# A change to a kernel

A Trainium2 kernel in raw Bass. Each change is traced through the code before it is run; then its result is given, and at the end why.

## The inputs

From the reference program:

~~~python
kernel_name = 'mk_flamingo_gated_d1_seqx_r8_ec5a22'
~~~

The reference program's inputs, by name, type and shape:

~~~text
x: float32 [8, 128, 512]
ctx_4096: float32 [8, 128, 512]
pos_BxS2: int32 [8, 128]
mask_BxSxS2_ik0: int32 [8, 128, 128]
g_xattn: float32 [1]
g_ffn: float32 [1]
L0_xattn_Wq: float32 [512, 4096]
L0_xattn_Wk: float32 [512, 1024]
L0_xattn_Wv: float32 [512, 1024]
L0_xattn_Wo: float32 [4096, 512]
L0_ffn_gate_w: float32 [513, 3]
L0_ffn_gate_b: float32 [3]
L0_ffn_w1: float32 [3, 512, 512]
L0_ffn_b1: float32 [3, 512]
L0_ffn_w2: float32 [3, 512, 512]
L0_ffn_b2: float32 [3, 512]
~~~

## The kernel

This version passes the check below. Parts that the changes do not touch are left out, as marked.

~~~python
from contextlib import ExitStack
import concourse.bass as bass
from concourse import mybir
ALU = mybir.AluOpType
ACT = mybir.ActivationFunctionType
AX = mybir.AxisListType
F32 = mybir.dt.float32
F32R = mybir.dt.float32r
I32 = mybir.dt.int32
P = 128
B = 8
E = 512
EC = E // P
H, KVH, D = 32, 8, 128
HG = H // KVH
GH = KVH // HG
HALF = D // 2
MAX_POS = 512
NX = 3
VISION = int(P * 0.3)
ROOT_SCALE = float(D) ** -0.25
MASKED = -2.0 ** 100
LN_EPS = 1e-5
UNITS = KVH * B
NROW = 4
NW = 4
NKV = 4
NST = 5
BH = B // 2
LAG_S, LAG_P, LAG_Y = 5, 6, 7
TILE_ORDER = "VVVVV" + "KKVKKKV" * 2 + "KKKV" * 2 + "VVVVV"
TILES_A = 27
VALUES_IN = (2, 3, 4, 5, 6)
VALUES_AT = (3, 4, 5, 6, 7)
KV_FIRST = 4
LAG_KV = 4
KV_AT = 3
FILL = LAG_S
BLANKS = 8
LN_AT = (7, 11, 13, 14)
X_AT = 19
PIECES = 2 * EC
W_PER = 2 * EC
W_B = 4 * EC
W_C = W_B + KVH * W_PER
Q_AT = 18
W_A = W_B + EC
AHEAD = 2
W_DVE = 2 * EC
EXPERT_ORDER = ((0, 0), (0, 1), (0, 2), (1, 0), (1, 1), (1, 2))
W_D = W_A + KVH * W_PER
W_END = W_C + len(EXPERT_ORDER) * EC
EXPERT_BLOCK = (0, 1, 4, 2, 3, 5)
NDENSE = 2
DENSE = [(b, e) for e in range(NX) for b in range(NDENSE)]
ITEMS = ([(slot, b) for slot in range(2) for b in range(NDENSE)] +
         [(1, b) for b in range(NDENSE, B)] + [(0, b) for b in range(NDENSE, B)])
CHOSEN = 2 * NDENSE
SLOT_EXPERTS = ((0, 1), (2, 1))
def build(nc, x, ctx_in, pos, mask, g_xattn, g_ffn, Wq, Wk, Wv, Wo, gate_w, gate_b, w1, b1, w2, b2,
          rope_rows, k_scratch, v_scratch, out):
    with ExitStack() as stack:
        def sb(name, shape, dt=F32):
            return stack.enter_context(nc.sbuf_tensor(name, shape, dt))
        def bank(name):
            return stack.enter_context(nc.psum_tensor(name, [P, 512], F32))
        def sem(name):
            return stack.enter_context(nc.semaphore(name))
# ... lines 69 to 103 left out
        sbanks = stack.enter_context(nc.psum_tensor("s", [P, 1024], F32))
# ... lines 105 to 111 left out
        def value_bank(n):
            return (ybank + [sbank, tbank])[n % 4] if n < 3 * BH else ybank[n % 2]
        def bank_user(n):
            return n - 4 if n < 3 * BH + 2 else n - 2
# ... lines 116 to 150 left out
        ratio_mm, tok0_in, route_mm, score_exp_in, score_exp = (
            sem("ratio_mm"), sem("tok0_in"), sem("route_mm"), sem("score_exp_in"), sem("score_exp"))
        route_step = sem("route_step")
# ... lines 154 to 162 left out
        def block_of(n, s):
            return big[:, n, s, :].rearrange("p (c n) -> p c n", c=EC)
# ... lines 165 to 169 left out
        def pair_at(j):
            return split[:, (2, 0)[j % 2], :, :]
# ... lines 172 to 174 left out
        def both(j):
            slot, b = ITEMS[j]
            if j < CHOSEN:
                return [dense_at[e][b] for e in SLOT_EXPERTS[slot]]
            return [[rows[:, NROW - 1, :], unread], [roped[:, :], rot[:, 0, :]]][j % 2]
        def turn_of(j):
            return (1, 0) if ITEMS[j][0] == 1 and j % 2 == 1 else (0, 1)
        rope4 = rope[:, :, :, :].rearrange("p c b t -> p (c b t)").rearrange("p (k n) -> p k n", n=E)
        b1row = [rope4[:, e, :] for e in range(NX)]
# ... lines 184 to 204 left out
        def w_target(n):
            if n < W_B:
                half, kind, c = n // (2 * EC), n // EC % 2, n % EC
                return ((wb, wa), (wa, wb))[half][kind][half], c
            kind, c = (n - W_B) // EC % 2, n % EC
            return (wa, wb)[kind][(n - W_B) // W_PER % 2], c
        def piece(s, k):
            half, c = k // EC, k % EC
            return cT[s][half][:, :, c, :]
        def staged(k):
            return (rows[:, k, :] if k < NROW else xacc[:, k - NROW, :]).rearrange("p (b t) -> p b t", b=BH)
        def heads(ap):
            return ap.rearrange("p (h k) -> p h k", h=HG)
        PASSES = ((0, 0), (0, 1), (1, 0))
        def project(pe, bank_, stationary, moving, ready=None):
            for c in range(EC):
                if ready is not None:
                    ready(c)
                for n, (s, m) in enumerate(PASSES):
                    mm = pe.matmul(bank_[:, :], stationary(s, c), moving(m, c),
                                   start=(c == 0 and n == 0), stop=(c == EC - 1 and n == 2))
            return mm
        def project_tile(pe, bank_, weights, h, source, half, ready=None):
            for c in range(EC):
                if ready is not None:
                    ready(c)
                for n, (s, m) in enumerate(PASSES):
                    mm = pe.matmul(bank_[:, :].rearrange("p (b t) -> p b t", b=BH),
                                   weights[s][:, c, h * P:(h + 1) * P],
                                   source[m][:, half * BH:(half + 1) * BH, c, :],
                                   start=(c == 0 and n == 0), stop=(c == EC - 1 and n == 2))
            return mm
        def q_lo_count(j, b, g):
            return j + (BH - (b - LAG_S) % BH)
        def groups(eng, unit):
            for b in range(B):
                unit(0, 0, b, b)
            with eng.Fori(1, KVH - 2, 2) as g:
                for par in (1, 0):
                    for b in range(B):
                        unit(g + (1 - par), par, b, B)
            for b in range(B):
                unit(KVH - 1, 1, b, B)
        def lagged(par, b, lag):
            return (par if b >= lag else 1 - par), (b - lag) % B
        def tile_a(m):
            keys = TILE_ORDER[m] == "K"
            n = TILE_ORDER[:m].count(TILE_ORDER[m])
            return keys, n // B, n % B, n
        def slot_a(m):
            slots = [k % NST for k in range(TILES_A)] + [0, 1, 2, 0, 0]
            return slots[m], slots[:m].count(slots[m])
        def stored_all(slot, until):
            return 16 * [slot_a(m)[0] for m in range(until)].count(slot)
        def staging(slot):
            if slot < 3:
                return split[:, slot, :, :]
            return kv[:, 2 * (slot - 3):2 * (slot - 2), :, :].rearrange("p n k d -> p n (k d)")
        def roped_k(n):
            return (roped, scores)[n % 2]
        def turned(n):
            return (rot, prob)[n % 2]
        def q_split(s, g_half, h):
            return big[:, 4 + g_half % 2, s, h * 512:(h + 1) * 512]
        def h_bank(hb):
            return qbank[hb] if hb < 2 else (sbank, tbank)[hb % 2]
        gate_bank = [pbank[0:8, :], obank[0:8, :]]
        gate_rows = [roped[0:8, :], unread[0:8, :]]
        def is_last(g, b):
            return isinstance(g, int) and g == KVH - 1
        def bcast(row, n):
            return row.rearrange("(a n) -> a n", a=1).to_broadcast([P, n])
        def store(sp, m):
            keys, half, k, n = tile_a(m)
            slot, _ = slot_a(m)
            sp.wait_ge((v_lo, k_lo)[keys], n + 1)
            if keys:
                dst = k_scratch[half * HG + k % HG, k // HG]
            else:
                dst = v_scratch[k, :, :, half * 512:(half + 1) * 512]
            sp.dma_start(dst, staging(slot).bitcast(F32)).then_inc(stored[slot], 16)
        def load_kv(sp, slot, g, b):
            sp.dma_start(kv[:, slot, 0:2, :].bitcast(F32), k_scratch[g, b // BH, :, :, b % BH * P:(b % BH + 1) * P]
                         ).then_inc(kv_in[slot], 16)
            sp.dma_start(kv[:, slot, 2:4, :].bitcast(F32), v_scratch[b, :, :, bass.ds(g * P, P)]
                         ).then_inc(kv_in[slot], 16)
        def expert_matrix(n):
            return EXPERT_ORDER[(n - W_C) // EC], (n - W_C) % EC
        def expert_chunk(n):
            (layer, e), k = expert_matrix(n)
            return (w1, w2)[layer][e, k * P:(k + 1) * P, :]
        def expert_target(n):
            at = EXPERT_BLOCK[(n - W_C) // EC]
            return [block_of(at, s) for s in range(2)], (n - W_C) % EC
        block = stack.enter_context(nc.Block())
        @block.sync
        def _(sp):
            def w_load(n, src):
                if n >= NW:
                    sp.wait_ge(w_lo, n - NW + 1)
                return sp.dma_start(wraw[:, n % NW, :], src)
            def c_load(k):
                sp.dma_start(staged(k), ctx_in[k // EC, k % EC].rearrange("p (b t) -> p b t", b=BH)
                             ).then_inc(c_in[k], 16)
# ... lines 309 to 346 left out
            def unit(g, par, b, past):
# ... lines 348 to 367 left out
                if past in VALUES_AT:
                    store(sp, TILES_A + VALUES_AT.index(past))
                if past == B and b == 0:
                    for k in range(NST):
                        sp.wait_ge(stored[k], stored_all(k, 4 * B))
# ... lines 373 to 397 left out
        def _(pe):
            def transpose4(bank_, src, done):
                for c in range(4):
                    mm = pe.transpose(bank_[:, c * P:(c + 1) * P], src(c), ident[:, :])
                mm.then_inc(done, 1)
            def row_transpose(t):
                pe.wait_ge(ln_row, t + 1)
                if t >= 2:
                    pe.wait_ge(row_lo, t - 1)
                else:
                    pe.wait_ge(rope_ok, 4)
                transpose4(trans[t % 2], lambda c: rows[:, t % NROW, c * P:(c + 1) * P], row_t)
            def rope_transpose(k):
                pe.wait_ge(rope_in[k // 2], 16 * BH)
                if k >= 2:
                    pe.wait_ge(rope_ok, k - 1)
                src = rope_rows_sb[k // 2]
                transpose4(rope_bank[k % 2], lambda c: src[:, 2 * (k % 2) + c // 2, c % 2 * P:(c % 2 + 1) * P], rope_t)
            def first_values():
                def part(c, b, s, m):
                    return pe.matmul(value_bank(b)[:, :], cT[s][0][:, b, c, :], wb[0][m][:, c, :],
                                     start=(c == 0 and (s, m) == (0, 0)), stop=(c == EC - 1 and (s, m) == (0, 1)))
                for c in range(EC - 1):
                    pe.wait_ge(w_hi, c + 1)
# ... lines 422 to 452 left out
            def value_tile(n):
                pe.wait_ge(v_lo, bank_user(n) + 1)
                project(pe, value_bank(n), lambda s, c: cT[s][n % B // BH][:, n % BH, c, :],
                        lambda s, c: wb[n // B][s][:, c, :]).then_inc(v_proj, 1)
            pe.wait_ge(blank_ok, 1)
            for n in range(BLANKS):
# ... lines 459 to 462 left out
            for m in range(BH, TILES_A):
                keys, half, k, n = tile_a(m)
                if keys:
# ... lines 466 to 474 left out
                    project_tile(pe, qbank[n % 2], wa[half], k % HG, [c[k // HG] for c in cT], 0,
                                 ready=(lambda c: pe.wait_ge(w_lo, EC + c + 1)) if n == 0 else None).then_inc(k_proj, 1)
                    if n == 0:
                        rope_transpose(2)
# ... lines 479 to 487 left out
            def unit(g, par, b, past):
                i = g * B + b
                def has(lag):
                    return past >= lag
                if has(LAG_S):
# ... lines 493 to 499 left out
                    score_products(bs)
                if has(LAG_P) and past != LAG_P:
                    transpose_probabilities(i - LAG_P, past)
                if b == 0:
# ... lines 504 to 519 left out
                if has(LAG_Y):
                    p3, b3 = lagged(par, b, LAG_Y)
                    pe.wait_ge(o_lo, i - LAG_Y + 1)
                    if b3 == 0:
                        pe.wait_ge(w_lo, g * W_PER + (W_B + W_PER))
                    if not (isinstance(g, int) and i - LAG_Y < 2):
                        pe.wait_ge(y_acc, i - LAG_Y - 1 + (b == 0))
                    output_product(p3, b3)
# ... lines 528 to 535 left out
            def score_products(bs):
                for h in range(HG):
                    q = [q_split(s, bs // BH, h)[:, bs % BH * P:(bs % BH + 1) * P] for s in range(2)]
                    pe.matmul(sbanks[:, 2 * h * P:(2 * h + 2) * P], q[0],
                              kv[:, bs % NKV, 0:2, :].rearrange("p m k -> p (m k)"), start=True, stop=False)
                    mm = pe.matmul(sbanks[:, 2 * h * P:(2 * h + 1) * P], q[1], kv[:, bs % NKV, 0, :],
                                   start=False, stop=True)
                mm.then_inc(s_done, 1)
            def transpose_probabilities(u, past):
                pe.wait_ge(p_norm, u + 1)
                if past >= LAG_P + 1:
                    pe.wait_ge(p_lo, u)
                transpose4(pbank, lambda c: prob[:, 1, c * P:(c + 1) * P], p_t)
            def output_product(p3, b3):
                project(pe, ybank[b3 % 2], lambda s, c: split[:, 2, s, c * P:(c + 1) * P],
                        lambda s, c: wb[p3][s][:, c, :]).then_inc(y_done, 1)
            def weighted_values(bs):
                for n, (s, m) in enumerate(PASSES):
                    mm = pe.matmul(obank[:, :], kv[:, bs % NKV, 2 + s, :], split[:, 1, m, :],
                                   start=(n == 0), stop=(n == 2))
                mm.then_inc(o_done, 1)
# ... lines 557 to 576 left out
            def h_transpose(hb):
                pe.wait_ge(h_row, hb + 1)
                if hb == 0:
                    pe.wait_ge(q_rot, UNITS)
                elif hb == 2:
                    pe.wait_ge(s_sum, UNITS)
                elif hb >= 4:
                    pe.wait_ge(h_lo, hb - 1)
                transpose4(h_bank(hb), lambda c: rows[:, hb % NROW, c * P:(c + 1) * P], h_t)
            def gate_products(hf):
                if hf == 0:
                    pe.wait_ge(gw_lo, 1)
                    pe.wait_ge(p_lo, UNITS)
                else:
                    pe.wait_ge(o_lo, UNITS)
                pe.wait_ge(h_lo, (hf + 1) * BH)
                for c in range(EC):
                    for m in range(2):
                        mm = pe.matmul(gate_bank[hf][:, :].rearrange("p (b t) -> p b t", b=BH), gws[:, c, :],
                                       xT[m][:, hf * BH:(hf + 1) * BH, c, :],
                                       start=(c == 0 and m == 0), stop=(c == EC - 1 and m == 1))
                mm.then_inc(gate_mm, 1)
            def dense(l, ready=None):
                b, e = DENSE[l]
                if b == 0:
                    pe.wait_ge(w_lo, W_C + (e + 1) * EC)
                if l < 2:
                    pe.wait_ge(h_lo, l + 1)
                else:
                    pe.wait_ge(d_z, l - 1)
                project(pe, qbank[l % 2], lambda a, c: xT[a][:, b, c, :], lambda a, c: w1_at[e][a][:, c, :],
                        ready=ready).then_inc(d_proj, 1)
            second_bank = [ybank[0], ybank[1], pbank, obank]
            def second_pick(j):
                slot, b = ITEMS[j]
                return pe.value_load(pick_row[0:1, 2 + slot, b:b + 1], min_val=2, max_val=5)
            def second_tile(j, n):
                if j == 0:
                    pe.wait_ge(w_lo, W_C + 5 * EC)
                if j == NDENSE:
                    pe.wait_ge(w_lo, W_END)
                pe.wait_ge(pair_lo, j + 1)
                if j < 2:
                    pe.wait_ge(y_acc, UNITS - 1 + j)
                elif j >= 4:
                    pe.wait_ge(f_acc, j - 3)
                project(pe, second_bank[j % 4], lambda a, c: pair_at(j)[:, a, c * P:(c + 1) * P],
                        lambda a, c: big[:, bass.ds(n, 1), a, c * 512:(c + 1) * 512].rearrange(
                            "p n k -> p (n k)")).then_inc(f2, 1)
            def last_second_tile(n):
                j = 2 * B - 1
                pe.wait_ge(pair_lo, j + 1)
                for hf in range(2):
                    pe.wait_ge(f_acc, j - 3 + hf)
                    to = (obank, ybank[0])[hf]
                    for c in range(EC):
                        w = [big[:, bass.ds(n, 1), m, c * 512 + hf * 256:c * 512 + (hf + 1) * 256].rearrange(
                            "p n k -> p (n k)") for m in range(2)]
                        for k, (a, m) in enumerate(PASSES):
                            mm = pe.matmul(to[:, 0:256], pair_at(j)[:, a, c * P:(c + 1) * P], w[m],
                                           start=(c == 0 and k == 0), stop=(c == EC - 1 and k == 2))
                    mm.then_inc((last_mm, f2)[hf], 1)
            def pair_first(j):
                slot, b = ITEMS[j]
                if j == CHOSEN:
                    pe.wait_ge(picks_ok, 1)
                    pe.wait_ge(h_lo, B)
                n = pe.value_load(pick_row[0:1, slot, b:b + 1], min_val=0, max_val=4)
                if j < CHOSEN + 2:
                    pe.wait_ge(d_z, len(DENSE) - 1 + j - CHOSEN)
                else:
                    pe.wait_ge(f_z, 2 * (j - CHOSEN - 1))
                project(pe, qbank[j % 2], lambda a, c: xT[a][:, b, c, :],
                        lambda a, c: big[:, bass.ds(n, 1), a, c * 512:(c + 1) * 512].rearrange(
                            "p n k -> p (n k)")).then_inc(f1, 1)
            def pair_transpose(j):
                pe.wait_ge(f_sel, j + 1)
                if j >= 1:
                    pe.wait_ge(pair_lo, j)
                transpose4(tbank, lambda c: both(j)[0][:, c * P:(c + 1) * P], f_t)
            def ratio_sums():
                pe.wait_ge(h_abs, B)
                pe.wait_ge(h_lo, B - 1)
                for k in range(2):
                    mm = pe.matmul(sbank[:, 64 + B * k:64 + B * (k + 1)], sel[:, k, :], absum[:, :],
                                   start=True, stop=True)
                mm.then_inc(ratio_mm, 1)
            def router(hf):
                if hf == 0:
                    pe.wait_ge(fold_ok, 1)
                pe.wait_ge(gate_in, hf + 1)
                pe.wait_ge(tok0_in, hf + 1)
                for b in range(hf * BH, (hf + 1) * BH):
                    pe.matmul(sbank[:, 4 * b:4 * b + 4], gate_rows[hf][:, b % BH * P:(b % BH + 1) * P],
                              fold[:, :], start=True, stop=True)
                if hf == 1:
                    pe.matmul(sbank[:, 4 * B:8 * B], sel[0:8, 1, :], tok0.rearrange("p b e -> p (b e)"),
                              start=True, stop=True).then_inc(route_mm, 1)
            groups(pe, unit)
            for b in range(5):
                drain_unit(b)
            dense(0)
            drain_unit(5)
            h_transpose(3)
            dense(1)
            drain_unit(6)
            h_transpose(4)
            h_transpose(5)
            dense(2)
            h_transpose(6)
            gate_products(0)
            h_transpose(7)
            dense(3)
            router(0)
            ratio_sums()
            gate_products(1)
            dense(4, ready=lambda c: router(1) if c == 2 else None)
            dense(5)
            pair_first(4)
            pair_transpose(0)
            n = second_pick(0)
            pair_first(5)
            pair_transpose(1)
            second_tile(0, n)
            n = second_pick(1)
            pair_transpose(2)
            second_tile(1, n)
            n = second_pick(2)
            pair_transpose(3)
            second_tile(2, n)
            n = second_pick(3)
            pair_transpose(4)
            second_tile(3, n)
            for j in range(CHOSEN + 2, 2 * B):
                n = second_pick(j - 2)
                pair_first(j)
                pair_transpose(j - 1)
                second_tile(j - 2, n)
            n = second_pick(2 * B - 2)
            pair_transpose(2 * B - 1)
            second_tile(2 * B - 2, n)
            last_second_tile(second_pick(2 * B - 1))
        @block.scalar
        def _(act):
            def w_split_hi(n, k, dst):
                act.wait_ge(w_in[k], (n // NW + 1) * 16)
                act.activation(dst, wraw[:, k, :], ACT.Copy).then_inc(w_hi, 1)
            def norm_row(which, b):
                if which == 0:
                    act.wait_ge(ln_nmr, 1)
                    if b < NROW:
                        act.wait_ge(c_lo, PIECES - NROW + b + 1)
                    else:
                        act.wait_ge(row_t, b - NROW + 1)
                else:
                    act.wait_ge(h_nmr, b + 1)
                    if b >= NROW:
                        act.wait_ge(h_t, b - NROW + 1)
                    else:
                        act.wait_ge(row_t, B)
                act.activation(rows[:, b % NROW, :], xacc[:, b, :], ACT.Identity, bias=nmr[:, which, b:b + 1],
                               scale=rstd[:, which, b:b + 1]).then_inc((ln_row, h_row)[which], 1)
            def row_hi_(t):
                act.wait_ge(row_t, t + 1)
                act.activation(xT[0][:, t, :, :].rearrange("p c t -> p (c t)"), trans[t % 2][:, :], ACT.Copy
                               ).then_inc(row_hi, 1)
            def c_hi_(k):
                act.wait_ge(c_in[k], 16)
                act.activation(piece(0, k), staged(k), ACT.Copy).then_inc(c_hi, 1)
            def tile_hi(m):
                keys, half, k, n = tile_a(m)
                slot, before = slot_a(m)
                if before:
                    act.wait_ge(stored[slot], 16 * before)
                if keys:
                    act.wait_ge(k_roped, n + 1)
                    act.activation(staging(slot)[:, 0, :], roped_k(n)[:, :], ACT.Copy).then_inc(u_hi, 1)
                else:
                    act.wait_ge(v_proj, n + 1)
                    act.activation(staging(slot)[:, 0, :], value_bank(n)[:, :], ACT.Copy).then_inc(u_hi, 1)
            def rope_copy(k):
                act.wait_ge(rope_t, k + 1)
                act.activation(rope[:, :, 2 * k:2 * k + 2, :],
                               rope_bank[k % 2][:, :].rearrange("p (b c t) -> p c b t", b=2, c=2), ACT.Copy,
                               scale=ROOT_SCALE).then_inc(rope_ok, 1)
            def w_hi_to(n):
                buf, c = w_target(n)
                w_split_hi(n, n % NW, buf[0][:, c, :])
            act.dma_start(wraw[:, 0, :], w_chunks[0]).then_inc(w_in[0], 16)
            act.wait_ge(c0_in, 16)
            act.activation(piece(0, 0)[:, 0:2, :], staged(0)[:, 0:2, :], ACT.Copy).then_inc(c0_half, 1)
            act.wait_ge(c_in[0], 16)
            act.activation(piece(0, 0)[:, 2:4, :], staged(0)[:, 2:4, :], ACT.Copy).then_inc(c_hi, 1)
            act.wait_ge(w_hi, 1)
            for k in range(1, EC):
# ... lines 772 to 778 left out
            for m in range(TILES_A):
# ... lines 780 to 794 left out
                if m == X_AT - 1:
                    norm_row(0, 0)
                    norm_row(0, 1)
                if m >= 1 and tile_a(m - 1)[0]:
                    tile_hi(m - 1)
                if not keys and m >= BH:
                    tile_hi(m)
                if 2 <= m < 2 + 2 * EC:
# ... lines 803 to 807 left out
            def unit(g, par, b, past):
                i = g * B + b
                def has(lag):
                    return past >= lag
# ... lines 812 to 816 left out
                if has(LAG_Y):
                    act.wait_ge(o_done, i - LAG_Y + 1)
                    if not (isinstance(g, int) and i - LAG_Y < 1):
                        act.wait_ge(y_done, i - LAG_Y)
                    act.activation(split[:, 2, 0, :], obank[:, :], ACT.Copy).then_inc(o_hi, 1)
                if b == 0 and past >= B:
                    act.wait_ge(y_done, g * B - B + 1)
                if b == EC:
                    if past >= B:
                        act.wait_ge(q_proj, g * B)
                    else:
                        act.wait_ge(k_proj, 2 * B)
                def weight_hi():
                    buf = wb[par] if b < EC else wa[1 - par]
                    act.wait_ge(w_in[b % NW], (g * 2 + ((W_A + b) // NW + 1)) * 16)
                    act.activation(buf[0][:, b % EC, :], wraw[:, b % NW, :], ACT.Copy).then_inc(w_hi, 1)
                if past > FILL:
                    weight_hi()
                if has(1):
                    _, bq = lagged(par, b, 1)
                    act.wait_ge(q_roped, i)
                    if past >= B:
                        act.wait_ge(s_done, s_done_before(i - 1, bq))
                    act.activation(q_split(0, bq // BH, bq % HG), roped[:, :], ACT.Copy).then_inc(q_hi, 1)
                if past <= FILL:
                    weight_hi()
                if has(LAG_P):
                    act.wait_ge(p_t, i - LAG_P + 1)
                    if past >= LAG_P + 1:
                        act.wait_ge(o_done, i - LAG_P)
                    act.activation(split[:, 1, 0, :], pbank[:, :], ACT.Copy).then_inc(p_hi, 1)
                if has(LAG_S):
                    exponentials(i - LAG_S, (b - LAG_S) % 2, past)
            def exponentials(u, turn, past):
                act.wait_ge(s_max, u + 1)
                if past >= LAG_S + 1:
                    act.wait_ge(p_norm, u)
                for h in range(HG):
                    a = act.activation(prob[:, 0, h * P:(h + 1) * P], scores[:, h * P:(h + 1) * P], ACT.Exp,
                                       bias=nmax[:, turn, h:h + 1], accum_out=psums[:, turn, h:h + 1])
                a.then_inc(s_exp, 1)
            def output_hi(u):
                act.wait_ge(o_done, u + 1)
                act.wait_ge(y_done, u)
                act.activation(split[:, 2, 0, :], obank[:, :], ACT.Copy).then_inc(o_hi, 1)
            def probability_hi(u):
                act.wait_ge(p_t, u + 1)
                act.wait_ge(o_done, u)
                act.activation(split[:, 1, 0, :], pbank[:, :], ACT.Copy).then_inc(p_hi, 1)
            def drain_unit(b):
                w_expert_hi(W_D + (0, 1, 2, 3, 5, 7)[b])
                if b == 0:
                    act.wait_ge(q_roped, UNITS)
                    act.wait_ge(s_done, s_done_before(UNITS - 1, B - 1))
                    act.activation(q_split(0, 1, HG - 1), roped[:, :], ACT.Copy).then_inc(q_hi, 1)
                if b < LAG_P:
                    probability_hi(UNITS + b - LAG_P)
            def s_done_before(t, bq):
                return t - bq % BH - BH + (bq == B - 1)
            def w_expert_hi(n):
                if n == W_C + EC:
                    act.wait_ge(q_proj, UNITS)
                if n == W_C + 2 * EC:
                    act.wait_ge(s_done, UNITS - BH)
                if n == W_C + 3 * EC:
                    act.wait_ge(y_done, UNITS - B)
                if n == W_C + 4 * EC:
                    act.wait_ge(y_done, UNITS)
                if n == W_C + 5 * EC:
                    act.wait_ge(s_done, UNITS)
                buf, k = expert_target(n)
                w_split_hi(n, n % NW, buf[0][:, k, :])
            def gate_copy(hf):
                act.wait_ge(gate_mm, hf + 1)
                act.activation(gate_rows[hf], gate_bank[hf], ACT.Copy).then_inc(gate_in, 1)
            def sum_abs(hb):
                if hb >= 1:
                    act.wait_ge(h_abs, hb)
                act.wait_ge(h_row, hb + 1)
                act.activation(unread, rows[:, hb % NROW, :], ACT.Abs, accum_out=absum[:, hb:hb + 1]
                               ).then_inc(h_abs, 1)
            def h_hi_(hb):
                act.wait_ge(h_t, hb + 1)
                act.activation(xT[0][:, hb, :, :].rearrange("p c t -> p (c t)"), h_bank(hb)[:, :], ACT.Copy
                               ).then_inc(h_hi, 1)
            def dense_act(l):
                b, e = DENSE[l]
                act.wait_ge(d_z, l + 1)
                act.activation(dense_at[e][b], dense_at[e][b], (ACT.Tanh, ACT.Gelu, ACT.Silu)[e]).then_inc(d_fn, 1)
            def pair_act(j):
                for n, which in enumerate(turn_of(j)):
                    e = SLOT_EXPERTS[ITEMS[j][0]][which]
                    act.wait_ge(f_z, 2 * (j - CHOSEN) + n + 1)
                    act.activation(both(j)[which], both(j)[which], (ACT.Tanh, ACT.Gelu, ACT.Silu)[e]).then_inc(f_fn, 1)
            def pair_hi_(j):
                act.wait_ge(f_t, j + 1)
                if j >= 2:
                    act.wait_ge(f2, j - 1)
                else:
                    act.wait_ge(y_done, UNITS)
                act.activation(pair_at(j)[:, 0, :], tbank[:, :], ACT.Copy).then_inc(pair_hi, 1)
            groups(act, unit)
            output_hi(UNITS - 7)
            drain_unit(0)
            exponentials(UNITS - 5, 1, B)
            output_hi(UNITS - 6)
            drain_unit(1)
            exponentials(UNITS - 4, 0, B)
            output_hi(UNITS - 5)
            drain_unit(2)
            exponentials(UNITS - 3, 1, B)
            output_hi(UNITS - 4)
            norm_row(1, 0)
            drain_unit(3)
            sum_abs(0)
            exponentials(UNITS - 2, 0, B)
            output_hi(UNITS - 3)
            h_hi_(0)
            norm_row(1, 1)
            w_expert_hi(W_D + 4)
            drain_unit(4)
            sum_abs(1)
            exponentials(UNITS - 1, 1, B)
            norm_row(1, 2)
            output_hi(UNITS - 2)
            h_hi_(1)
            norm_row(1, 3)
            w_expert_hi(W_D + 6)
            drain_unit(5)
            norm_row(1, 4)
            output_hi(UNITS - 1)
            h_hi_(2)
            sum_abs(2)
            h_hi_(3)
            w_expert_hi(W_D + 8)
            sum_abs(3)
            norm_row(1, 5)
            norm_row(1, 6)
            w_expert_hi(W_D + 9)
            h_hi_(4)
            h_hi_(5)
            w_expert_hi(W_D + 10)
            sum_abs(4)
            dense_act(0)
            norm_row(1, 7)
            sum_abs(5)
            h_hi_(6)
            dense_act(1)
            w_expert_hi(W_D + 11)
            sum_abs(6)
            h_hi_(7)
            sum_abs(7)
            gate_copy(0)
            w_expert_hi(W_D + 12)
            gate_copy(1)
            act.wait_ge(score_exp_in, 1)
            act.activation(exps, logit, ACT.Exp).then_inc(score_exp, 1)
            dense_act(2)
            dense_act(3)
            w_expert_hi(W_D + 13)
            w_expert_hi(W_D + 14)
            dense_act(4)
            w_expert_hi(W_D + 15)
            dense_act(5)
            w_expert_hi(W_D + 16)
            pair_hi_(0)
            w_expert_hi(W_D + 17)
            pair_act(4)
            w_expert_hi(W_D + 18)
            pair_hi_(1)
            w_expert_hi(W_D + 19)
            pair_act(5)
            pair_hi_(2)
            pair_hi_(3)
            pair_hi_(4)
            for j in range(CHOSEN + 2, 2 * B):
                pair_hi_(j - 1)
                pair_act(j)
            pair_hi_(2 * B - 1)
            act.wait_ge(last_acc, 1)
            act.dma_start(out[B - 1][:, 0:256], xacc[:, B - 1, 0:256]).then_inc(out_done, 16)
        @block.gpsimd
        def _(pool):
            pool.dma_start(posi[:, :], pos).then_inc(pos_in, 16)
            pool.memset(gw[:, :, :], 0.0).then_inc(pool_const, 1)
            pool.memset(ident[:, :], 0.0).then_inc(ident_ok, 1)
            pool.wait_ge(ident_ok, 1)
            pool.affine_select(out=ident[:, :], in_=ident[:, :], compare_op=ALU.not_equal, fill=1.0, base=0,
                               pattern=[[-1, P]], channel_multiplier=1).then_inc(ident_ok, 1)
            pool.memset(mhalf[:, :], -0.5).then_inc(pool_const, 1)
            pool.memset(sel[:, :, :], 1.0).then_inc(pool_const, 1)
            pool.wait_ge(pool_const, 3)
            pool.affine_select(out=sel[:, 0, :], in_=sel[:, 0, :], compare_op=ALU.is_ge, fill=0.0, base=-VISION,
                               pattern=[[0, P]], channel_multiplier=1).then_inc(pool_const, 1)
            pool.affine_select(out=sel[:, 1, :], in_=sel[:, 1, :], compare_op=ALU.is_gt, fill=0.0, base=VISION,
                               pattern=[[0, P]], channel_multiplier=-1).then_inc(pool_const, 1)
            pool.affine_select(out=sel[:, 2, :], in_=sel[:, 2, :], compare_op=ALU.is_gt, fill=0.0, base=1,
                               pattern=[[0, P]], channel_multiplier=-1).then_inc(pool_const, 1)
            pool.wait_ge(pos_in, 16)
            pool.tensor_copy(posf[:, 0, :], posi[:, :]).then_inc(pos_step, 1)
            pool.wait_ge(pos_step, 1)
            pool.tensor_scalar(posf[:, 1, :], posf[:, 0, :], 0.0, float(MAX_POS), ALU.is_lt, ALU.mult
                              ).then_inc(pos_step, 1)
            pool.wait_ge(pos_step, 2)
            pool.tensor_tensor(posf[:, 2, :], posf[:, 0, :], posf[:, 1, :], ALU.add).then_inc(pos_step, 1)
            pool.wait_ge(pos_step, 3)
            pool.tensor_scalar(posi[:, :], posf[:, 2, :], 0.0, float(MAX_POS - 1), ALU.max, ALU.min
                              ).then_inc(pos_ok, 1)
            pool.wait_ge(pos_ok, 1)
            for b in range(B):
                pool.indirect_dma_start(rope_rows_sb[b // BH][:, b % BH, :], None, rope_rows[:, :],
                                        bass.IndirectOffsetOnAxis(ap=posi[:, b:b + 1], axis=0)
                                        ).then_inc(rope_in[b // BH], 16)
            def w_split_lo(n, buf, c):
                pool.wait_ge(w_hi, n + 1)
                pool.tensor_tensor(buf[1][:, c, :], wraw[:, n % NW, :], buf[0][:, c, :].bitcast(F32), ALU.subtract
                                   ).then_inc(w_lo, 1)
            def w_expert_lo(n):
                w_split_lo(n, *expert_target(n))
            def key_lo(m):
                _, _, _, n = tile_a(m)
                pool.wait_ge(u_hi, m + 1)
                x = staging(slot_a(m)[0])
                pool.tensor_tensor(x[:, 1, :], roped_k(n)[:, :], x[:, 0, :].bitcast(F32), ALU.subtract
                                  ).then_inc(k_lo, 1)
            pool.wait_ge(w_lo, W_DVE)
            for m in range(TILES_A):
                keys, half, k, n = tile_a(m)
                if keys:
                    pool.wait_ge(k_rot, n + 1)
                    if n >= 2:
                        pool.wait_ge(k_lo, n - 1)
                    pool.tensor_tensor(roped_k(n)[:, :], turned(n)[:, 0, :], turned(n)[:, 1, :], ALU.add
                                       ).then_inc(k_roped, 1)
                if m >= 1 and tile_a(m - 1)[0]:
                    key_lo(m - 1)
                if 2 <= m < 2 + 2 * EC:
                    w_split_lo(W_DVE + m - 2, *w_target(W_DVE + m - 2))
                if Q_AT <= m < Q_AT + EC:
                    w_split_lo(W_B + m - Q_AT, *w_target(W_B + m - Q_AT))
                if m == LN_AT[-1]:
                    pool.wait_ge(ln_var, 1)
                    pool.tensor_tensor(rstd[:, 0, :], rstd[:, 0, :], mhalf[:, :], ALU.pow).then_inc(ln_rstd, 1)
            def unit(g, par, b, past):
                i = g * B + b
                def has(lag):
                    return past >= lag
                def weight_lo():
                    buf = wb[par] if b < EC else wa[1 - par]
                    pool.wait_ge(w_hi, g * W_PER + (W_A + b + 1))
                    pool.tensor_tensor(buf[1][:, b % EC, :], wraw[:, b % NW, :],
                                       buf[0][:, b % EC, :].bitcast(F32), ALU.subtract).then_inc(w_lo, 1)
                if has(1):
# ... lines 1070 to 1082 left out
            def normalise(u, turn, past):
                pool.wait_ge(s_rec, u + 1)
                if past >= LAG_S + 1:
                    pool.wait_ge(p_t, u)
                pool.tensor_tensor(heads(prob[:, 1, :]), heads(prob[:, 0, :]),
                                   prec[:, turn, :].unsqueeze(2).to_broadcast([P, HG, P]), ALU.mult
                                   ).then_inc(p_norm, 1)
            def h_pow(hb):
                pool.wait_ge(h_var, hb + 1)
                pool.tensor_tensor(rstd[:, 1, hb:hb + 1], rstd[:, 1, hb:hb + 1], mhalf[:, 0:1], ALU.pow
                                   ).then_inc(h_rstd, 1)
# ... lines 1094 to 1127 left out
        def _(dve):
            def subtract_hi(dst, src, hi, done):
                dve.tensor_tensor(dst, src, hi.bitcast(F32), ALU.subtract).then_inc(done, 1)
            def row_lo_(t):
                dve.wait_ge(row_hi, t + 1)
                subtract_hi(xT[1][:, t, :, :].rearrange("p c t -> p (c t)"), trans[t % 2][:, :],
                            xT[0][:, t, :, :].rearrange("p c t -> p (c t)"), row_lo)
            def c_lo_(k):
                dve.wait_ge(c_hi, k + 1)
                subtract_hi(piece(1, k), staged(k), piece(0, k), c_lo)
            def value_lo(m):
                _, _, _, n = tile_a(m)
                dve.wait_ge(u_hi, m + 1)
                x = staging(slot_a(m)[0])
                subtract_hi(x[:, 1, :], value_bank(n)[:, :], x[:, 0, :], v_lo)
            def rotate(to, bank_, half, done, between=None):
                def table(k, a, z):
                    return rope[a:z, k, half * BH:(half + 1) * BH, :].rearrange("p b t -> p (b t)")
                dve.tensor_tensor(to[:, 0, :], bank_[:, :], table(0, 0, D), ALU.mult)
                dve.tensor_tensor(to[0:HALF, 1, :], bank_[HALF:D, :], table(1, HALF, D), ALU.mult)
                if between is not None:
                    between()
                dve.tensor_tensor(to[HALF:D, 1, :], bank_[0:HALF, :], table(1, 0, HALF), ALU.mult
                                  ).then_inc(done, 1)
            def w_lo_(n):
                buf, c = w_target(n)
                dve.wait_ge(w_hi, n + 1)
                subtract_hi(buf[1][:, c, :], wraw[:, n % NW, :], buf[0][:, c, :], w_lo)
# ... lines 1156 to 1171 left out
            for m in range(TILES_A):
                keys, half, k, n = tile_a(m)
                if keys:
# ... lines 1175 to 1184 left out
                    rotate(turned(n), qbank[n % 2], k // HG, k_rot)
                if m > BH and not tile_a(m - 1)[0]:
                    value_lo(m - 1)
                if m in LN_AT:
# ... lines 1189 to 1193 left out
                if m == LN_AT[-1]:
                    dve.wait_ge(ln_step, 2 * B)
                    dve.tensor_scalar(rstd[:, 0, :], mv[:, 0, :, 1], LN_EPS, None, ALU.add).then_inc(ln_var, 1)
                if m == X_AT - 2:
                    dve.wait_ge(ln_rstd, 1)
# ... lines 1199 to 1213 left out
            def unit(g, par, b, past):
                i = g * B + b
                def has(lag):
                    return past >= lag
# ... lines 1218 to 1237 left out
                if has(LAG_P):
                    probability_lo(i - LAG_P)
                if is_last(g, b) and b == B - 1:
                    dve.wait_ge(q_proj, UNITS)
                    dve.wait_ge(q_roped, UNITS - 1)
                    rotate(rot, qbank[b % 2], b // BH, q_rot, between=lambda: reciprocals(i - LAG_S, (b - LAG_S) % 2))
                else:
                    if has(LAG_S):
# ... lines 1246 to 1248 left out
            def output_lo(u):
                dve.wait_ge(o_hi, u + 1)
                subtract_hi(split[:, 2, 1, :], obank[:, :], split[:, 2, 0, :], o_lo)
            def probability_lo(u):
                dve.wait_ge(p_hi, u + 1)
                subtract_hi(split[:, 1, 1, :], pbank[:, :], split[:, 1, 0, :], p_lo)
            def mask_and_max(u, bs):
                dve.wait_ge(s_done, u + 1)
                dve.tensor_tensor(heads(scores[:, :]), score_parts[:, :, 1, :],
                                  limit[:, bs, :].unsqueeze(1).to_broadcast([P, HG, P]), ALU.add
                                  ).then_inc(s_part, 1)
                dve.wait_ge(s_part, u + 1)
                dve.tensor_tensor(heads(scores[:, :]), score_parts[:, :, 0, :], heads(scores[:, :]),
                                  ALU.add).then_inc(s_sum, 1)
                dve.wait_ge(s_sum, u + 1)
                dve.tensor_reduce(nmax[:, bs % 2, :], heads(scores[:, :]), AX.X, ALU.max, negate=True
                                  ).then_inc(s_max, 1)
            def reciprocals(u, turn):
                dve.wait_ge(s_exp, u + 1)
                dve.reciprocal(prec[:, turn, :], psums[:, turn, :]).then_inc(s_rec, 1)
            def add_output(u, b3):
                dve.wait_ge(y_done, u + 1)
                dve.scalar_tensor_tensor(out=xacc[:, b3, :], in0=ybank[b3 % 2][:, :], scalar=gates[:, 0:1],
                                         in1=xacc[:, b3, :], op0=ALU.mult, op1=ALU.add).then_inc(y_acc, 1)
            def h_lo_(hb):
                dve.wait_ge(h_hi, hb + 1)
                subtract_hi(xT[1][:, hb, :, :].rearrange("p c t -> p (c t)"), h_bank(hb)[:, :],
                            xT[0][:, hb, :, :].rearrange("p c t -> p (c t)"), h_lo)
            def h_stats(hb):
                dve.wait_ge(y_acc, UNITS - B + hb + 1)
                dve.bn_stats(bn[:, 1, hb, :], xacc[:, hb, :]).then_inc(h_step, 1)
                dve.wait_ge(h_step, 2 * hb + 1)
                dve.bn_aggr(mv[:, 1, hb, :], bn[:, 1, hb, :]).then_inc(h_step, 1)
                dve.wait_ge(h_step, 2 * hb + 2)
                dve.tensor_scalar(rstd[:, 1, hb:hb + 1], mv[:, 1, hb, 1:2], LN_EPS, None, ALU.add
                                  ).then_inc(h_var, 1)
            def h_neg_mean(hb):
                dve.wait_ge(h_rstd, hb + 1)
                dve.scalar_tensor_tensor(out=nmr[:, 1, hb:hb + 1], in0=mv[:, 1, hb, 0:1], scalar=-1.0,
                                         in1=rstd[:, 1, hb:hb + 1], op0=ALU.mult, op1=ALU.mult).then_inc(h_nmr, 1)
# ... lines 1289 to 1357 left out
            def first_token(hf):
                dve.wait_ge(gate_in, hf + 1)
                dve.tensor_tensor(tok0[:, hf * BH:(hf + 1) * BH, :],
                                  gate_rows[hf].rearrange("p (b t) -> p b t", t=P)[:, :, 0:1].to_broadcast([8, BH, 4]),
                                  fold[:, :].unsqueeze(1).to_broadcast([8, BH, 4]), ALU.mult).then_inc(tok0_in, 1)
# ... lines 1363 to 1366 left out
            def then(ins):
                ins.then_inc(route_step, 1)
                steps[0] += 1
            def settle():
                dve.wait_ge(route_step, steps[0])
            def tt(o, a, b_, op):
                then(dve.tensor_tensor(o, a, b_, op))
            def ts(o, a, s1, s2, op0, op1=ALU.bypass):
                then(dve.tensor_scalar(o, a, s1, s2, op0, op1) if s2 is not None
                     else dve.tensor_scalar(o, a, s1, None, op0))
            def over_e(ap, n):
                return ap.unsqueeze(2).to_broadcast([P, n, NX])
            def over_b(ap, n):
                return ap.unsqueeze(1).to_broadcast([P, n, NX])
            def flat(ap):
                return ap.rearrange("p t b e -> p (t b) e")
            def flat2(ap):
                return ap.rearrange("p t b -> p (t b)")
            dve.wait_ge(ratio_mm, 1)
            ts(text, sbank[:, 64:64 + B], 1.0 / ((P - VISION) * E), None, ALU.mult)
            ts(vision, sbank[:, 64 + B:64 + 2 * B], 1.0 / (VISION * E), 1e-8, ALU.mult, ALU.add)
            settle()
# ... lines 1389 to 1424 left out
            then(dve.tensor_copy(pick_row[:, 0, :], out_of[:, 0, :]))
            ts(pick_row[:, 2, :], out_of[:, 0, :], 2.0, None, ALU.add)
            dve.tensor_copy(masks[:, :, :], out_of[:, :, :]).then_inc(picks_ok, 1)
            settle()
# ... lines 1429 to 1441 left out
            def pair_select(j):
                slot, b = ITEMS[j]
                if j < CHOSEN:
                    dve.wait_ge(d_fn, DENSE.index((b, (1, 2)[slot])) + 1)
                else:
                    dve.wait_ge(f_fn, 2 * (j - CHOSEN) + 2)
                dve.copy_predicated(both(j)[0], masks[:, slot, b:b + 1].to_broadcast([P, 512]), both(j)[1]
                                    ).then_inc(f_sel, 1)
            def pair_lo_(j):
                dve.wait_ge(pair_hi, j + 1)
                subtract_hi(pair_at(j)[:, 1, :], tbank[:, :], pair_at(j)[:, 0, :], pair_lo)
            def ranked_weights():
                own = score[:, 0, :, :]
                tt(top, own[:, :, 0], own[:, :, 1], ALU.max)
                tt(spare, own[:, :, 0], own[:, :, 1], ALU.min)
                settle()
                tt(weight1, top, own[:, :, 2], ALU.max)
                tt(pair_inv, top, own[:, :, 2], ALU.min)
                settle()
                tt(weight2, spare, pair_inv, ALU.max)
                settle()
            def weight_sums():
                tt(top, weight1, weight2, ALU.add)
                tt(spare, ge[:, :, 0], ge[:, :, 2], ALU.mult)
                tt(pair_inv, out_of[:, 0, :], ge[:, :, 1], ALU.mult)
                settle()
                ts(top, top, 1e-8, None, ALU.add)
                tt(spare, spare, pair_inv, ALU.add)
                settle()
                then(dve.reciprocal(pair_inv, top))
                ts(text, spare, -1.0, 1.0, ALU.mult, ALU.add)
                settle()
            def slot_weights():
                ts(pair_inv, pair_inv, gates[:, 1:2], None, ALU.mult)
                settle()
                tt(weight1, weight1, pair_inv, ALU.mult)
                tt(weight2, weight2, pair_inv, ALU.mult)
                settle()
                tt(parts[:, 0, :], weight1, spare, ALU.mult)
                tt(parts[:, 1, :], weight2, spare, ALU.mult)
                tt(parts[:, 2, :], weight2, text, ALU.mult)
                tt(parts[:, 3, :], weight1, text, ALU.mult)
                settle()
                tt(weight[:, :, :], parts[:, 0:2, :], parts[:, 2:4, :], ALU.add)
                settle()
            def bias_weights():
                tt(parts[:, 0:2, :], weight[:, :, :], out_of[:, :, :], ALU.mult)
                tt(coef[:, :, 0], weight[:, 0, :], in_it[:, 0, :], ALU.mult)
                tt(coef[:, :, 2], weight[:, 1, :], in_it[:, 1, :], ALU.mult)
                settle()
                dve.tensor_tensor(coef[:, :, 1], parts[:, 0, :], parts[:, 1, :], ALU.add).then_inc(coef_ok, 1)
                dve.wait_ge(coef_ok, 1)
            def added(b):
                return ITEMS.index((1, b)) + 1
            def bias(n):
                b, e = n // NX, n % NX
                if n == 0:
                    dve.wait_ge(b2_in, 16 * NX)
                if e == 0:
                    dve.wait_ge(f_acc, added(b))
                else:
                    dve.wait_ge(f_bias, n)
                dve.scalar_tensor_tensor(out=xacc[:, b, :], in0=b2row[e], scalar=coef[:, b, e:e + 1],
                                         in1=xacc[:, b, :], op0=ALU.mult, op1=ALU.add).then_inc(f_bias, 1)
            def add_slot(j):
                slot, b = ITEMS[j]
                if slot == 1 and b < NDENSE:
                    dve.wait_ge(f_acc, b + 1)
                if slot == 0 and b >= NDENSE:
                    dve.wait_ge(f_bias, (b + 1) * NX)
                dve.wait_ge(f2, j + 1)
                dve.scalar_tensor_tensor(out=xacc[:, b, :], in0=(ybank[0], ybank[1], pbank, obank)[j % 4][:, :],
                                         scalar=weight[:, slot, b:b + 1], in1=xacc[:, b, :], op0=ALU.mult, op1=ALU.add
                                         ).then_inc(f_acc, 1)
            dense_z(4)
            pair_select(0)
            dense_z(5)
            pair_select(1)
            pair_add(4)
            pair_lo_(0)
            pair_select(2)
            pair_select(3)
            pair_add(5)
            pair_lo_(1)
            pair_select(4)
            pair_lo_(2)
            ranked_weights()
            weight_sums()
            slot_weights()
            pair_lo_(3)
            add_slot(0)
            bias_weights()
            pair_select(5)
            add_slot(1)
            add_slot(2)
            pair_lo_(4)
            add_slot(3)
            bias(0)
            bias(1)
            done = 2
            for j in range(CHOSEN + 2, 2 * B):
                later = 0 if j == 2 * B - 1 else 2 if B + 2 <= j < B + 6 else 1
                pair_add(j)
                pair_lo_(j - 1)
                if j < 2 * B - 1:
                    bias(done)
                    done += 1
                    if j < B + 2:
                        bias(done)
                        done += 1
                        later = 0
                pair_select(j)
                add_slot(j - 2)
                for n in range(done, done + later):
                    bias(n)
                done += later
            assert done == B * NX
            pair_lo_(2 * B - 1)
            add_slot(2 * B - 2)
            for hf in range(2):
                dve.wait_ge((last_mm, f2)[hf], (1, 2 * B)[hf])
                dve.wait_ge(f_bias, B * NX)
                at = slice(hf * 256, (hf + 1) * 256)
                dve.scalar_tensor_tensor(out=xacc[:, B - 1, at], in0=(obank, ybank[0])[hf][:, 0:256],
                                         scalar=weight[:, 0, B - 1:B], in1=xacc[:, B - 1, at],
                                         op0=ALU.mult, op1=ALU.add).then_inc((last_acc, f_acc)[hf], 1)
_INS = ["x", "ctx_4096", "pos_BxS2", "mask_BxSxS2_ik0", "g_xattn", "g_ffn", "L0_xattn_Wq", "L0_xattn_Wk",
        "L0_xattn_Wv", "L0_xattn_Wo", "L0_ffn_gate_w", "L0_ffn_gate_b", "L0_ffn_w1", "L0_ffn_b1",
        "L0_ffn_w2", "L0_ffn_b2"]
def kernel(**inputs):
    import numpy as np
    import concourse.bacc as bacc
    from concourse.bass_utils import run_bass_kernel_spmd as run
    nc = bacc.Bacc("TRN2", target_bir_lowering=False, num_devices=1)
    arrays, args = {}, []
    for name in _INS:
        if name == "ctx_4096":
            args.append(None)
            continue
        a = np.ascontiguousarray(inputs[name].T if name == "pos_BxS2" else inputs[name])
        arrays[f"in_{name}"] = a
        args.append(nc.dram_tensor(f"in_{name}", a.shape, mybir.dt.from_np(a.dtype), kind="ExternalInput").ap())
    freq = np.float32(1) / np.power(np.float32(10000.0), np.arange(0, D, 2, dtype=np.float32) / np.float32(D))
    angle = np.arange(MAX_POS, dtype=np.float32)[:, None] * freq[None, :]
    table = np.concatenate([np.cos(angle), np.cos(angle), np.sin(angle), -np.sin(angle)], axis=1)
    arrays["rope_rows"] = table
    context = np.ascontiguousarray(
        inputs["ctx_4096"].reshape(2, BH, P, EC, P).transpose(0, 3, 4, 1, 2)).reshape(2, EC, P, BH * P)
    arrays["ctx_t"] = context
    args[1] = nc.dram_tensor("ctx_t", context.shape, F32, kind="ExternalInput").ap()
    rope_rows = nc.dram_tensor("rope_rows", table.shape, F32, kind="ExternalInput").ap()
    k_scratch = nc.dram_tensor("k_scratch", (KVH, 2, P, 2, BH * P), F32, kind="Internal").ap()
    v_scratch = nc.dram_tensor("v_scratch", (B, P, 2, KVH * P), F32, kind="Internal").ap()
    out = nc.dram_tensor("out", (B, P, E), F32, kind="ExternalOutput").ap()
    build(nc, *args, rope_rows, k_scratch, v_scratch, out)
    r = run(nc, [arrays], core_ids=[0])
    return r.results[0]["out"]
~~~

## The check

Each version is built for the chip and then run in the instruction-level simulator with its race detector on. The run must end, and the outputs must be finite and agree with the reference within bounds. A version can fail by a data race, a semaphore race, a deadlock, NaN or inf, wrong values, a read of memory that it has not written, or a refusal by the build. The simulator fills memory that was never written with NaN and refuses most reads of bytes that still belong to an earlier tile.

## Change 1, to the kernel above

~~~diff
--- before.py
+++ after.py
@@ -687,8 +687,8 @@
             gate_products(0)
             h_transpose(7)
             dense(3)
+            ratio_sums()
             router(0)
-            ratio_sums()
             gate_products(1)
             dense(4, ready=lambda c: router(1) if c == 2 else None)
             dense(5)
@@ -903,8 +903,10 @@
                 b, e = DENSE[l]
                 act.wait_ge(d_z, l + 1)
                 act.activation(dense_at[e][b], dense_at[e][b], (ACT.Tanh, ACT.Gelu, ACT.Silu)[e]).then_inc(d_fn, 1)
-            def pair_act(j):
+            def pair_act(j, between=None):
                 for n, which in enumerate(turn_of(j)):
+                    if n == 1 and between is not None:
+                        between()
                     e = SLOT_EXPERTS[ITEMS[j][0]][which]
                     act.wait_ge(f_z, 2 * (j - CHOSEN) + n + 1)
                     act.activation(both(j)[which], both(j)[which], (ACT.Tanh, ACT.Gelu, ACT.Silu)[e]).then_inc(f_fn, 1)
@@ -985,8 +987,7 @@
             w_expert_hi(W_D + 18)
             pair_hi_(1)
             w_expert_hi(W_D + 19)
-            pair_act(5)
-            pair_hi_(2)
+            pair_act(5, between=lambda: pair_hi_(2))
             pair_hi_(3)
             pair_hi_(4)
             for j in range(CHOSEN + 2, 2 * B):
@@ -1527,8 +1528,8 @@
             pair_lo_(2)
             ranked_weights()
             weight_sums()
+            pair_lo_(3)
             slot_weights()
-            pair_lo_(3)
             add_slot(0)
             bias_weights()
             pair_select(5)
~~~

### Trace

1. Hunks in order.
   - PE: `ratio_sums()` now precedes `router(0)`. Touches `sbank` columns 64:80 and 0:16, `ratio_mm`, `h_abs`, `h_lo`, `gate_in`, `tok0_in`.
   - ACT: `pair_act` gains `between`, run before its second activation.
   - ACT: `pair_hi_(2)` moves between the two activations of `pair_act(5)`. Touches `roped`, `rot`, `tbank`, `split[:, 2]`, `f_z`, `f_fn`, `f_t`, `f2`, `pair_hi`.
   - DVE: `pair_lo_(3)` precedes `slot_weights()`. Touches `tbank`, `split[:, 0]`, `pair_lo`.

2. Can the earlier `ratio_sums` hang? It waits `h_abs` 8 and `h_lo` 7. ACT runs `h_hi_(7)`, then `sum_abs(7)`, then `gate_copy(0)`. `h_hi_(7)` needs `h_t` 8 from `h_transpose(7)`, issued on PE before `dense(3)`. None of these ACT steps needs `router(0)`. If `first_token(0)` stands before the last `h_lo_` on DVE, it needs only `gate_in` 1, from `gate_products(0)`, which is already issued. No cycle shows.

3. Are older contents of `sbank` still in use? `h_bank(6)` is `sbank`. `h_lo` 7 means `h_lo_(6)` has read it, and that read itself waited for `h_hi_(6)`. The wait `pe.wait_ge(h_lo, B - 1)` closes this for both writers. Every matmul here is a one-instruction group with `start=True`, so clearing written bits between the groups loses no sum.

4. Who reads `sbank` after `ratio_mm`? DVE does `dve.wait_ge(ratio_mm, 1)`, then `ts(text, sbank[:, 64:64 + B], ...)` and the `vision` read. Formerly PE issued router(0)'s four matmuls before the ratio matmuls, and matmuls complete in program order, so `ratio_mm` 1 also meant router(0) was finished. Now `ratio_mm` reaches 1 before router(0) begins its writes to `sbank[:, 0:16]`. Does anything else order those writes with the DVE reads?

5. router(0) waits for `fold_ok` 1, `gate_in` 1 and `tok0_in` 1. The last is incremented by `first_token(0)` on DVE. In the passing order, PE reached `ratio_sums` only after `tok0_in` 1, so `first_token(0)` had to precede DVE's `ratio_mm` wait, or that version would hang. `fold` is read by `first_token(0)`, so it also predates the ratio reads. Thus all three waits can be met before either ratio read. After `first_token(0)`, PE may start router(0) while DVE goes on to `text` and `vision`.

6. Could left-out DVE lines order them? A `first_token(1)` before the ratio reads would need `gate_products(1)`, behind router(0), and would order this pair. It would, however, release router(1) with `tok0_in` 2 before those reads, leaving router(1)'s four-column outputs in the same bank unordered with them in the passing kernel. Under a bank-level check that placement is excluded. `dense(3)` precedes router(0) and proves nothing about it. The left-out lines are not otherwise relied on.

7. The byte ranges are disjoint: 64:80 read, 0:16 written. The Trainium skill's PSUM page says that is no protection: TensorE writing and VectorE reading one bank and quadrant together is a collision even at disjoint columns. Both accesses span all 128 partitions of `sbank`. The access pair therefore conflicts.

8. Can `pair_hi_(2)` inside `pair_act(5)` hang? `turn_of(5)` is (1, 0). ACT waits `f_z` 3, activates, waits `f_t` 3 and `f2` 1, then waits `f_z` 4. `pair_transpose(2)` needs `f_sel` 3 and `pair_lo` 2. DVE issues `pair_select(2)`, `pair_select(3)`, `pair_add(5)`, `pair_lo_(1)`; the last needs only `pair_hi` 2, already given. `pair_add` is partly left out, but printed `f_fn` 4 is needed only by the later `pair_select(5)`. `f2` 1 needs `second_tile(0)`, whose last weight is `W_D + 19` or earlier, split before `pair_act(5)`. The buffers `split[:, 2]` and `roped`/`rot` are separate.

9. `pair_lo_(3)` earlier: it needs `pair_hi` 4, hence `f_t` 4 and `f2` 2. `second_tile(1)` has j below 4 and waits for no `f_acc`; `pair_transpose(3)` needs `pair_lo` 3 and `f_sel` 4, both earlier on DVE. `weight_sums` ends with `settle()`, so `slot_weights` still reads completed values. `split[:, 0]` is not one of its operands.

10. The ACT and DVE moves close. The PE swap removes the order between router(0)'s writes and DVE's ratio reads in `sbank`. The numbers themselves would likely stay right, so the forecast is a PSUM bank conflict reported as a race; the remaining doubt is whether disjoint columns in one bank are reported.

Verdict before the run: it fails with a data race (chance of passing: 30 in 100).

### Result

The version failed with a data race.

~~~text
PsumBankConflict: PSUM bank conflict (core 0): DVE READ(s) and the earlier PE WRITE(s) both use PSUM bank 2, partitions 0-31, and nothing orders them: the earlier instruction is PE instruction #3030 and engine DVE is only synchronized with PE instructions through #3026.
Prior Instruction I-3035 :  PE Matmult out=[dt.float32@s_set+12:[[1024, 128], [1, 4]]] in=[dt.float32@fold_set:[[4, 8], [1, 4]], dt.float32@roped_set+384:[[512, 8], [1, 128]]] start_tensor_calc=True stop_tensor_calc=True tile_size=(32, 128) tile_position=(0, 0) 
Current Instruction I-7874 : DVE TensorScalarPtr wait:S[ratio_mm]>=1 out=[dt.float32@scores_set:[[512, 128], [1, 8]]] in=[dt.float32@s_set+64:[[1024, 128], [1, 8]], 0.00002170138888888889] op0=AluOpType.mult reverse0=False op1=AluOpType.bypass reverse1=False apply_transpose=False is_tensor_scalar_addr=False is_scalar_tensor_tensor=False is_tensor_tensor_scan=False negate_second_output=False  update:S[route_step]++1
~~~

## Trying a fix

Steps 4 to 7 found it: router(0)'s I-3035, PE #3030, is unordered with DVE's `text` read I-7874, synchronized only through #3026. Router(0) must follow both ratio reads; their two `route_step` increments supply that order and keep `ratio_sums()` first.

~~~diff
--- before.py
+++ after.py
@@ -665,4 +665,5 @@
                 if hf == 0:
                     pe.wait_ge(fold_ok, 1)
+                    pe.wait_ge(route_step, 2)
                 pe.wait_ge(gate_in, hf + 1)
                 pe.wait_ge(tok0_in, hf + 1)
~~~

The wait holds all router(0) writes behind both the `text` and `vision` reads. DVE was synchronized only through #3026 there, so those reads need nothing behind router(0). The next printed `settle()` likely orders later `route_step` increments after the counted two. The main risk is the left-out start of `steps`: an earlier increment would make count 2 too low. The ACT and DVE moves should hold. Chance of passing: 87 in 100.

The patched version passed the check.

The patched version passed, not run on a chip. The wait cures the fault: `router(0)` writes `sbank` after both ratio reads, and `ratio_sums()` stays first. That `route_step` 2 means those reads rests on left-out lines, which set the start of `steps`; the pass agrees. Given up is the reads' overlap with `gate_products(1)`, queued behind `router(0)`; their overlap with `router(0)` itself was the fault. Restoring the PE order would also mend it. The ACT and DVE moves were not tested alone.

## Why change 1 failed

The rule is that two engines may not use one PSUM bank and quadrant at once unless something orders them. It comes from the message and the PSUM page. Before the change, PE's program order protected these lines: matmuls complete in that order, so the increment that ends `ratio_sums()` also covered `router(0)`.

A chip is exposed too (not run). The PSUM page reports `PSUM_COLLISION`, status 1004 and mostly wrong data for the colliding read when the accesses overlap in time.

The trace in hindsight. The forecast was right. Step 5 decided it: all of `router(0)`'s waits can be met before the ratio reads. Step 6 excluded an early `first_token(1)` by inference about left-out lines, and the message bears the conclusion out. Its reason is incomplete: `router(1)` runs inside `dense(4)`, which first waits for `d_z` 3, and the DVE line that raises it is left out, so `tok0_in` 2 alone does not release `router(1)`. Step 7 supplied the bank rule.

Step 10 is false for a chip in "The numbers themselves would likely stay right": by the PSUM page, a colliding reader mostly gets wrong data. The result settles its doubt, since disjoint columns in one bank are reported.

Recounts hold: `pair_hi_(2)` needs `f_t` 3 and `f2` 1, `pair_lo_(3)` needs `pair_hi` 4, and `W_C + 5 * EC` equals `W_D + 16`. Step 8 leaned partly on the left-out `pair_add`. The patched version keeps both pair moves and the earlier `ratio_sums()`, and it ran to the end, so none of them brings a hang there.

To carry over. When two matmul groups that share a PSUM bank swap places around a semaphore increment, list which writes the increment no longer covers and check them against the waiter's reads by bank and quadrant, not by column.
